# Cross-attention and routed FFN: rework of the batch-end handshakes around the output projection, the residual load and the x1 store

A Trainium2 kernel in raw Bass, reviewed for correctness before it was run.

## The reference

~~~python
import numpy as np
import jax
import jax.numpy as jnp
def _softmax(x, axis=-1):
    return jax.nn.softmax(x, axis=axis)
def _gelu(x):
    return jax.nn.gelu(x, approximate=True)
def _silu(x):
    return jax.nn.silu(x)
def _sigmoid(x):
    return jax.nn.sigmoid(x)
def _layernorm(x, axis=-1, eps=1e-05):
    m = jnp.mean(x, axis=axis, keepdims=True)
    v = jnp.var(x, axis=axis, keepdims=True)
    return (x - m) / jnp.sqrt(v + eps)
def _scatter_add(tgt, idx, src, axis=0):
    return tgt.at[idx].add(src)
def _segment_sum(src, seg, n):
    return jax.ops.segment_sum(src, seg, n)
kernel_name = 'mk_xattn_ffn_d1_seqx_r4_284fc3'
def setup_inputs(seed: int=0):
    np.random.seed(seed)
    _w = jnp.asarray
    def _rec_inputs():
        import jax
        import jax.numpy as jnp
        _rk = jax.random.key(seed)
        x = 0.002226 + 0.9996 * jax.random.normal(jax.random.fold_in(_rk, 1), (8, 256, 256), jnp.float32)
        _lenS = 256 - jax.random.randint(jax.random.fold_in(_rk, 7), (8,), 0, max(1, 256 // 4) + 1, jnp.int32)
        _lenS2 = 120 - jax.random.randint(jax.random.fold_in(_rk, 8), (8,), 0, max(1, 120 // 4) + 1, jnp.int32)
        _ctx_1024P = jax.random.normal(jax.random.fold_in(_rk, 11), (8, 16, 256), jnp.float32)
        _ctx_1024c = jax.random.dirichlet(jax.random.fold_in(_rk, 511), 0.3 * jnp.ones((16,), jnp.float32), (8, 120))
        _ctx_1024t = jnp.einsum('bsk,bkd->bsd', _ctx_1024c, _ctx_1024P)
        _ctx_1024t = _ctx_1024t * jax.lax.rsqrt(jnp.mean(jnp.square(_ctx_1024t)) + 1e-12) * 0.953939
        ctx_1024 = -0.000125008 + 0.999885 * (_ctx_1024t + 0.3 * jax.random.normal(jax.random.fold_in(_rk, 611), (8, 120, 256), jnp.float32))
        return (x, ctx_1024)
    x, ctx_1024 = _rec_inputs()
    def _L0_xattn_setup():
        import jax, jax.numpy as jnp
        import numpy as np
        EPS = 1e-05
        def layer_norm(x, g, b):
            mu = jnp.mean(x, axis=-1, keepdims=True)
            var = jnp.var(x, axis=-1, keepdims=True)
            return (x - mu) * jax.lax.rsqrt(var + EPS) * g + b
        key = jax.random.key(seed)
        ks = jax.random.split(key, 8)
        dim, heads, dim_head = (256, 16, 64)
        inner = heads * dim_head
        b, n, m = (8, 1024, 64)
        s = dim ** (-0.5)
        return {'x': jax.random.normal(ks[0], (b, n, dim), jnp.float32), 'latents': jax.random.normal(ks[1], (b, m, dim), jnp.float32), 'ln_m_g': jnp.ones((dim,), jnp.float32), 'ln_m_b': jnp.zeros((dim,), jnp.float32), 'ln_l_g': jnp.ones((dim,), jnp.float32), 'ln_l_b': jnp.zeros((dim,), jnp.float32), 'Wq': jax.random.normal(ks[2], (dim, inner), jnp.float32) * s, 'Wkv': jax.random.normal(ks[3], (dim, 2 * inner), jnp.float32) * s, 'Wout': jax.random.normal(ks[4], (inner, dim), jnp.float32) * s}
    _L0_xattn_all = _L0_xattn_setup()
    _L0_xattn_in = {k: v for k, v in _L0_xattn_all.items() if k in ('ln_m_g', 'ln_m_b', 'ln_l_g', 'ln_l_b', 'Wq', 'Wkv', 'Wout')}
    del _L0_xattn_all
    def _L0_ffn_setup():
        import jax, jax.numpy as jnp
        import numpy as np
        TOP_K = 2
        key = jax.random.key(seed)
        ks = jax.random.split(key, 5)
        B, T, D, F, E = (4, 512, 256, 1024, 8)
        s = 0.02
        return {'x': jax.random.normal(ks[0], (B, T, D), jnp.float32), 'gate_w': jax.random.normal(ks[1], (D, E), jnp.float32) * s, 'w1': jax.random.normal(ks[2], (E, D, F), jnp.float32) * s, 'w3': jax.random.normal(ks[3], (E, D, F), jnp.float32) * s, 'w2': jax.random.normal(ks[4], (E, F, D), jnp.float32) * s}
    _L0_ffn_all = _L0_ffn_setup()
    _L0_ffn_in = {k: v for k, v in _L0_ffn_all.items() if k in ('gate_w', 'w1', 'w3', 'w2')}
    del _L0_ffn_all
    return {'x': x, 'ctx_1024': ctx_1024, 'L0_xattn_ln_m_g': _L0_xattn_in['ln_m_g'], 'L0_xattn_ln_m_b': _L0_xattn_in['ln_m_b'], 'L0_xattn_ln_l_g': _L0_xattn_in['ln_l_g'], 'L0_xattn_ln_l_b': _L0_xattn_in['ln_l_b'], 'L0_xattn_Wq': _L0_xattn_in['Wq'], 'L0_xattn_Wkv': _L0_xattn_in['Wkv'], 'L0_xattn_Wout': _L0_xattn_in['Wout'], 'L0_ffn_gate_w': _L0_ffn_in['gate_w'], 'L0_ffn_w1': _L0_ffn_in['w1'], 'L0_ffn_w3': _L0_ffn_in['w3'], 'L0_ffn_w2': _L0_ffn_in['w2']}
def reference(x, ctx_1024, L0_xattn_ln_m_g, L0_xattn_ln_m_b, L0_xattn_ln_l_g, L0_xattn_ln_l_b, L0_xattn_Wq, L0_xattn_Wkv, L0_xattn_Wout, L0_ffn_gate_w, L0_ffn_w1, L0_ffn_w3, L0_ffn_w2):
    import jax
    import jax.numpy as jnp
    def _L0_xattn_ref(x, latents, ln_m_g, ln_m_b, ln_l_g, ln_l_b, Wq, Wkv, Wout):
        import jax, jax.numpy as jnp
        import numpy as np
        EPS = 1e-05
        def layer_norm(x, g, b):
            mu = jnp.mean(x, axis=-1, keepdims=True)
            var = jnp.var(x, axis=-1, keepdims=True)
            return (x - mu) * jax.lax.rsqrt(var + EPS) * g + b
        heads, dim_head = (16, 64)
        scale = dim_head ** (-0.5)
        x = layer_norm(x, ln_m_g, ln_m_b)
        lat = layer_norm(latents, ln_l_g, ln_l_b)
        b, m, _ = lat.shape
        q = lat @ Wq
        kv_input = jnp.concatenate([x, lat], axis=1)
        kv = kv_input @ Wkv
        k, v = jnp.split(kv, 2, axis=-1)
        def split_heads(t):
            return t.reshape(t.shape[0], t.shape[1], heads, dim_head).transpose(0, 2, 1, 3)
        q, k, v = (split_heads(q), split_heads(k), split_heads(v))
        dots = jnp.einsum('bhid,bhjd->bhij', q, k) * scale
        attn = jax.nn.softmax(dots, axis=-1)
        out = jnp.einsum('bhij,bhjd->bhid', attn, v)
        out = out.transpose(0, 2, 1, 3).reshape(b, m, heads * dim_head)
        return out @ Wout
    def _L0_ffn_ref(x, gate_w, w1, w3, w2):
        import jax, jax.numpy as jnp
        import numpy as np
        TOP_K = 2
        logits = jnp.einsum('btd,de->bte', x, gate_w)
        probs = jax.nn.softmax(logits, axis=-1)
        expert_weights, expert_indices = jax.lax.top_k(probs, TOP_K)
        expert_weights = expert_weights / expert_weights.sum(-1, keepdims=True)
        E = w1.shape[0]
        out = jnp.zeros_like(x)
        for i in range(E):
            wi = jnp.where(expert_indices == i, expert_weights, 0.0).sum(-1)
            h = jax.nn.silu(jnp.einsum('btd,df->btf', x, w1[i])) * jnp.einsum('btd,df->btf', x, w3[i])
            out = out + jnp.einsum('btf,fd->btd', h, w2[i]) * wi[..., None]
        return out
    x = x + _L0_xattn_ref(ctx_1024, _layernorm(x, axis=-1), L0_xattn_ln_m_g, L0_xattn_ln_m_b, L0_xattn_ln_l_g, L0_xattn_ln_l_b, L0_xattn_Wq, L0_xattn_Wkv, L0_xattn_Wout)
    x = x + _L0_ffn_ref(_layernorm(x, axis=-1), L0_ffn_gate_w, L0_ffn_w1, L0_ffn_w3, L0_ffn_w2)
    return x
_drawn_inputs = setup_inputs
def setup_inputs(seed=0):
    import zlib
    import numpy as np
    out = dict(_drawn_inputs(seed))
    spreads = {'L0_xattn_ln_m_g': (1.0, 0.2),
     'L0_xattn_ln_m_b': (0.0, 0.1),
     'L0_xattn_ln_l_g': (1.0, 0.2),
     'L0_xattn_ln_l_b': (0.0, 0.1)}
    factors = {'L0_ffn_gate_w': 8.467}
    for name, (base, spread) in spreads.items():
        noise = np.random.default_rng([zlib.crc32(name.encode()), seed]).standard_normal(out[name].shape)
        drawn = base * np.exp(spread * noise) if base else spread * noise
        out[name] = jnp.asarray(drawn.astype(out[name].dtype))
    for name, factor in factors.items():
        out[name] = (out[name] * factor).astype(out[name].dtype)
    return out
~~~

## The kernel before

This version passed the check below.

Parts that the change does not touch are left out, as marked.

~~~python
import concourse.bass as bass
from concourse import mybir
from contextlib import ExitStack
def cross_attention_then_routed_ffn(
    nc: bass.Bass,
    x: bass.AP,
    context: bass.AP,
    ln_m_g: bass.AP,
    ln_m_b: bass.AP,
    ln_l_g: bass.AP,
    ln_l_b: bass.AP,
    Wq: bass.AP,
    Wkv: bass.AP,
    Wout: bass.AP,
    gate_w: bass.AP,
    w1: bass.AP,
    w3: bass.AP,
    w2: bass.AP,
    out: bass.AP,
):
    fp32, fp32r, bf16 = mybir.dt.float32, mybir.dt.float32r, mybir.dt.bfloat16
    i32, u32 = mybir.dt.int32, mybir.dt.uint32
    ALU = mybir.AluOpType
    ACT = mybir.ActivationFunctionType
    AX = mybir.AxisListType.X
    P = 128
    B, NQ, D = x.shape
    NCTX = context.shape[1]
    NKV = NCTX + NQ
    INNER = Wq.shape[1]
    DH = 64
    PAIRS = INNER // P
    DC = D // P
    QC = NQ // P
    KC = -(-NKV // P)
    KROWS = [min(P, NKV - P * c) for c in range(KC)]
    LNT = 1 + QC
    TPP = 2 * QC
    SCALE = DH ** -0.5
    HALF = INNER // 2
    EPS = 1e-5
    TOK = B * NQ // P
    E, _, F = w1.shape
    FC = F // P
    FH = F // 2
    TILES = (2 * B * NQ + E * P) // P
    SLOTS = TILES * P
    assert TILES % 2 == 0 and QC == 2 and DC == 2 and KC == 3 and PAIRS == 8
    PIECES = 6
    PW = DC * F // 2
    W3AT, W2AT, WCOLS = DC * F, 2 * DC * F, 2 * DC * F + FC * D
    x1_dram = nc.dram_tensor("x1_scratch", (TOK * P, D), fp32, kind="Internal").ap()
    xs_dram = nc.dram_tensor("slot_rows", (SLOTS, D), fp32, kind="Internal").ap()
    ys_dram = nc.dram_tensor("slot_outputs", (SLOTS, D), fp32, kind="Internal").ap()
    stack = ExitStack()
    sems = {}
    def sem(name):
        if name not in sems:
            sems[name] = stack.enter_context(nc.semaphore(name))
        return sems[name]
    with stack:
        def sb(name, shape, dt, ctx=stack):
            return ctx.enter_context(nc.sbuf_tensor(name, shape, dt))
# ... lines 64 to 78 left out
        wv_s = sb("wv_s", [P, 2, DC, INNER], fp32r, attn)
        wo_s = sb("wo_s", [P, 2, PAIRS, D], fp32r, attn)
        qT = sb("qT", [P, 2, 2, NQ], fp32r, attn)
        kT = sb("kT", [P, 2, 2, NKV], fp32r, attn)
# ... lines 83 to 102 left out
        W = sb("W", [P, 2, 2, WCOLS], fp32r)
# ... lines 104 to 134 left out
        banks = [stack.enter_context(nc.psum_tensor(f"bank{n}", [P, 512], fp32)) for n in range(8)]
        PROJ, SCORE, TRANS, ACC, HEADS = banks[0:2], banks[2:4], banks[4:6], banks[6], banks[7]
        def wait(eng, s, value):
            if not (isinstance(value, int) and value <= 0):
                eng.wait_ge(s, value)
        def split_product(outp, stationary, moving, first, last, **kw):
            for n, (a, b) in enumerate(((0, 0), (0, 1), (1, 0))):
                ins = nc.tensor.matmul(outp, stationary(a), moving(b), start=first and n == 0,
                                       stop=last and n == 2, **kw)
            return ins
        ITEMS = [["q", "k"] for _ in range(PAIRS)]
# ... lines 146 to 148 left out
        OFFSET = [sum(len(i) for i in ITEMS[:q]) for q in range(PAIRS + 1)]
        AHEAD = DC + 2 + KC
        assert OFFSET[PAIRS] % 2 == 0
        def step_items(b, q):
            b, q = b + q // PAIRS, q % PAIRS
            found = []
            for n, what in enumerate(ITEMS[q]):
                ahead = what[0] == "x" or what[:2] == ("v", 0) or (q == PAIRS - 1 and what in ("q", "k"))
                if not (isinstance(b, int) and b + ahead >= B):
                    found.append((b * OFFSET[PAIRS] + (AHEAD + OFFSET[q] + n), (AHEAD + OFFSET[q] + n) % 2,
                                  what, b + 1 if ahead else b))
            return found
        FIRST_X = [(d, d % 2, ("x", 0, d), 0) for d in range(DC)]
        FIRST_QKV = [(DC + n, (DC + n) % 2, what, 0) for n, what in enumerate(["q", "k"] + [("v", 0, c) for c in range(KC)])]
        def steps(eng, step):
            step(0, 0)
            step(0, 1)
            with eng.Fori(0, B - 1) as b:
                for q in range(2, PAIRS + 2):
                    step(b, q)
            for q in range(2, PAIRS + 2):
                step(B - 1, q)
        def stage_on(b, q, lag):
            return not (isinstance(b, int) and not 0 <= b * PAIRS + q - lag < B * PAIRS)
        def tile_steps(eng, step):
            for t in range(3):
# ... lines 175 to 180 left out
        def tile_on(t):
            return not (isinstance(t, int) and not 0 <= t < TILES)
        xin_loaded, xin_free = sem("xin_loaded"), sem("xin_free")
        xres_loaded, x1_stored = sem("xres_loaded"), sem("x1_stored")
        small_loaded, stage_loaded = sem("small_loaded"), sem("stage_loaded")
        w_hi, w_ready = sem("w_hi"), sem("w_ready")
        consts, turns_taken = sem("consts"), sem("turns_taken")
        prep_step, fin_step, route_step = sem("prep_step"), sem("fin_step"), sem("route_step")
        z_ready, affine_done, kvT_ready = sem("z_ready"), sem("affine_done"), sem("kvT_ready")
        proj_done, proj_free = sem("proj_done"), sem("proj_free")
        qk_hi, qk_ready, v_ready = sem("qk_hi"), sem("qk_ready"), sem("v_ready")
        scores_done, max_done, exp_done = sem("scores_done"), sem("max_done"), sem("exp_done")
        trans_done, pt_act, pt_dve, av_done = sem("trans_done"), sem("pt_act"), sem("pt_dve"), sem("av_done")
        rinv_done, o_ready = sem("rinv_done"), sem("o_ready")
        oT_done, oT_hi, oT_ready, wout_done = sem("oT_done"), sem("oT_hi"), sem("oT_ready"), sem("wout_done")
        x1_ready, xn_ready = sem("x1_ready"), sem("xn_ready")
        raw_loaded, raw_hi, pieces_ready = [sem(f"raw_loaded{n}") for n in range(2)], sem("raw_hi"), sem("pieces_ready")
        zero_set, xs_zeroed, scattered = sem("zero_set"), sem("xs_zeroed"), sem("scattered")
        xnT_done, xnT_ready, gates_done, lg_done = sem("xnT_done"), sem("xnT_ready"), sem("gates_done"), sem("lg_done")
        gate_exp, routed, both_ready, ranks_done = sem("gate_exp"), sem("routed"), sem("both_ready"), sem("ranks_done")
        xg_loaded, xg_trans, xg_hi, xg_ready = [sem(f"xg_loaded{n}") for n in range(2)], sem("xg_trans"), sem("xg_hi"), sem("xg_ready")
        h_done, silu_done, g_done = sem("h_done"), sem("silu_done"), sem("g_done")
        gT_done, gT_hi, gT_ready = sem("gT_done"), sem("gT_hi"), sem("gT_ready")
        y_done, y_copied, y_stored = sem("y_done"), sem("y_copied"), [sem(f"y_stored{n}") for n in range(2)]
        yk_gathered, xf_loaded, half_sum, out_ready, out_stored = (
            [sem(f"yk_gathered{n}") for n in range(4)], [sem(f"xf_loaded{n}") for n in range(4)], sem("half_sum"),
            sem("out_ready"), [sem(f"out_stored{n}") for n in range(4)])
        block = stack.enter_context(nc.Block())
        x_rows = x.rearrange("b (c p) d -> b p c d", p=P)
        x1_rows = x1_dram.rearrange("(b c p) d -> b p c d", p=P, c=QC)
        xs_rows = xs_dram.rearrange("(t p) d -> t p d", p=P)
        ys_rows = ys_dram.rearrange("(t p) d -> t p d", p=P)
        out_rows = out.rearrange("b (c p) d -> (b c) p d", p=P)
        x1_tiles = x1_dram.rearrange("(t p) d -> t p d", p=P)
        def zero_fill_source():
            return zero[:, :].rearrange("p (o d) -> p o d", o=1).broadcast_to([P, TILES, D])
        @block.sync
        def _(sp):
            def load_xin(b):
                wait(sp, xin_free, b)
                sp.dma_start(xin[0:NCTX, 0, :], context[b]).then_inc(xin_loaded, 16)
                sp.dma_start(xin[:, 1:LNT, :], x_rows[b]).then_inc(xin_loaded, 16)
            def load_xres(b):
                wait(sp, x1_ready, b)
                sp.dma_start(xres[:, :, :], x_rows[b]).then_inc(xres_loaded, 16)
            def store_x1(b):
                sp.wait_ge(x1_ready, b + 1)
                sp.dma_start(x1_rows[b], x1[:, :, :]).then_inc(x1_stored, 16)
            sp.wait_ge(consts, 1)
            load_xin(0)
            sp.dma_start(stage[:, 0, :].rearrange("p (c n) -> p c n", c=DC),
                         Wkv[:, 0:INNER].rearrange("(c p) n -> p c n", p=P)).then_inc(stage_loaded, 16)
            sp.dma_start(stage[:, 1, :].rearrange("p (c n) -> p c n", c=DC),
                         Wq.rearrange("(c p) n -> p c n", p=P)).then_inc(stage_loaded, 16)
            sp.dma_start(stage[:, 2, :].rearrange("p (c n) -> p c n", c=DC),
                         Wkv[:, INNER:2 * INNER].rearrange("(c p) n -> p c n", p=P)).then_inc(stage_loaded, 16)
            sp.dma_start(stage[:, 3, :].rearrange("p (c n) -> p c n", c=PAIRS),
                         Wout.rearrange("(c p) n -> p c n", p=P)).then_inc(stage_loaded, 16)
            for n, vector in enumerate((ln_m_g, ln_m_b, ln_l_g, ln_l_b)):
                sp.dma_start(affine[:, n, :], vector.rearrange("(c p) -> p c", p=P), allow_slow_non_contiguous=True).then_inc(small_loaded, 16)
            sp.dma_start(gate_sb[:, :, :], gate_w.rearrange("(c p) e -> p c e", p=P)).then_inc(small_loaded, 16)
            load_xres(0)
            with sp.Fori(0, B - 1) as b:
                load_xin(b + 1)
                store_x1(b)
                load_xres(b + 1)
            store_x1(B - 1)
            sp.wait_ge(zero_set, 1)
            sp.dma_start(xs_dram.rearrange("(t p) d -> p t d", p=P), zero_fill_source()).then_inc(xs_zeroed, 16)
            def load_slots(t, par):
                if tile_on(t):
                    wait(sp, xg_trans, t - 1)
                    sp.dma_start(xg[:, par, :], xs_rows[t]).then_inc(xg_loaded[par], 16)
            def store_y(t, par):
                sp.wait_ge(y_copied, t + 1)
                sp.dma_start(ys_rows[t], y_sb[:, par, :]).then_inc(y_stored[par], 16)
            sp.wait_ge(scattered, 32 * TOK)
            load_slots(0, 0)
            load_slots(1, 1)
            def step(t, par):
                load_slots(t + 2 if not isinstance(t, int) or t + 2 < TILES else TILES, par)
                if not isinstance(t, int) or t >= 1:
                    store_y(t - 1, 1 - par)
            step(0, 0)
# ... lines 265 to 279 left out
            for s in out_stored:
                sp.wait_ge(s, 16 * TOK // 4)
            sp.wait_ge(x1_stored, 16 * B)
        @block.gpsimd
        def _(pool):
# ... lines 285 to 290 left out
            def load_piece(e, n):
                if n < 2 * DC:
                    src = (w1, w3)[n // DC][e, (n % DC) * P:(n % DC + 1) * P, :]
                    dst = raw[:, n % 2, :]
                else:
                    src = w2[e, (n - 2 * DC) * FH:(n - 2 * DC + 1) * FH, :].rearrange("(c p) d -> p c d", p=P)
                    dst = raw[:, n % 2, :].rearrange("p (c d) -> p c d", d=D)
# ... lines 298 to 312 left out
            def split_kvT(b):
                for d in range(DC):
                    pool.wait_ge(affine_done, 2 * DC * b + 2 * (d + 1))
                    pool.sem_inc(turns_taken, 1)
                    nc.gpsimd.tensor_copy(kvT[:, 0, d, :], kvT_f[:, d, :]).then_inc(kvT_ready, 1)
                    pool.wait_ge(kvT_ready, 2 * DC * b + 2 * d + 1)
                    nc.gpsimd.tensor_tensor(kvT[:, 1, d, :], kvT_f[:, d, :], kvT[:, 0, d, :],
                                            ALU.subtract).then_inc(kvT_ready, 1)
            split_kvT(0)
            pool.wait_ge(w_ready, 4)
            split_expert(0)
            with pool.Fori(1, B) as b:
# ... lines 325 to 332 left out
                                    pattern=[[1, P]], channel_multiplier=-1).then_inc(consts, 1)
            nc.gpsimd.affine_select(out=before[:, :, :], in_=before[:, :, :], compare_op=ALU.is_gt, fill=0.0,
                                    base=0, pattern=[[1, E], [-1, E]], channel_multiplier=0).then_inc(consts, 1)
            pool.wait_ge(xs_zeroed, 16)
            pool.wait_ge(routed, 1)
            for i in range(TOK):
                for k in range(2):
                    nc.gpsimd.indirect_dma_start(
                        out=xs_dram, out_offset=bass.IndirectOffsetOnAxis(ap=slot_of[:, k, i:i + 1], axis=0),
                        in_=xn_all[:, i, :], in_offset=None).then_inc(scattered, 16)
            for e in range(1, E):
                if e >= 2:
                    start = pool.value_load(first_tile[0:1, e - 1:e], min_val=0, max_val=TILES)
                    pool.wait_ge(y_done, start)
                    pool.sem_inc(turns_taken, 1)
                split_expert(e)
            for s in y_stored:
                pool.wait_ge(s, 16 * TILES // 2)
            for i in range(TOK):
                wait(pool, out_ready, i - 3)
                for k in range(2):
                    nc.gpsimd.indirect_dma_start(
                        out=yk[:, i % 4, k, :], out_offset=None, in_=ys_dram,
                        in_offset=bass.IndirectOffsetOnAxis(ap=slot_of[:, k, i:i + 1], axis=0)).then_inc(yk_gathered[i % 4], 16)
        @block.scalar
        def _(act):
            def q_or_k_hi(n, bank, what, x_pair, par):
                act.wait_ge(proj_done, n + 1)
                if what == "q":
                    nc.scalar.activation(qT[:, par, 0, :], PROJ[bank][:, 0:NQ], ACT.Copy, scale=SCALE).then_inc(qk_hi, 1)
                else:
                    nc.scalar.activation(kT[:, par, 0, :], PROJ[bank][:, 0:NKV], ACT.Copy).then_inc(qk_hi, 1)
            for n, w in enumerate((wk_s, wq_s, wv_s, wo_s)):
                act.wait_ge(stage_loaded, 16 * 4 if n == 3 else 16 * 4)
                nc.scalar.activation(w[:, 0, :, :], stage[:, n, :].rearrange("p (c m) -> p c m", c=w.shape[2]),
                                     ACT.Copy).then_inc(w_hi, 1)
            for item in FIRST_QKV[0:2]:
                q_or_k_hi(*item[:3], 0, 0)
            act.wait_ge(consts, 4)
            def step(b, q):
                s = b * PAIRS + q
                if stage_on(b, q, 2):
                    act.wait_ge(oT_done, s - 1)
                    wait(act, wout_done, s - 2)
                    nc.scalar.activation(oT[:, 0, :], HEADS[:, QC * P:2 * QC * P], ACT.Copy).then_inc(oT_hi, 1)
                if stage_on(b, q, -1):
                    wait(act, scores_done, TPP * s)
                    for item in step_items(b, q)[0:2]:
                        q_or_k_hi(*item[:3], s, (q + 1) % 2)
                for j in range(TPP):
                    if stage_on(b, q, 0):
                        t = s * TPP + j
                        act.wait_ge(max_done, t + 1)
                        wait(act, trans_done, t - 7)
                        nc.scalar.activation(probs[:, q % 2, j, 0:NKV], SCORE[j % 2][:, 0:NKV], ACT.Exp,
                                             bias=negmax[:, q % 2, j:j + 1],
                                             accum_out=rowsum[:, q % 2, j:j + 1]).then_inc(exp_done, 1)
                    if stage_on(b, q, 1) and j % 2 == 0:
                        t = (s - 1) * TPP + j
                        act.wait_ge(trans_done, t + 1)
                        wait(act, av_done, t - 3)
                        nc.scalar.activation(probsT[:, j, :, :], TRANS[0][:, 0:KC * P].rearrange("p (c n) -> p c n", c=KC),
                                             ACT.Copy).then_inc(pt_act, 1)
            steps(act, step)
            act.wait_ge(lg_done, 1)
            nc.scalar.activation(ex[:, :, :], lg[:, :, :], ACT.Exp).then_inc(gate_exp, 1)
            def xg_split(t, par):
                act.wait_ge(xg_trans, t + 1)
                wait(act, h_done, 4 * (t - 1))
                nc.scalar.activation(xgT[:, par, 0, :, :], HEADS[:, 0:D].rearrange("p (c n) -> p c n", c=DC),
                                     ACT.Copy).then_inc(xg_hi, 1)
            xg_split(0, 0)
            def tile_step(t, par, u):
                if tile_on(t + 1):
                    xg_split(t + 1, 1 - par)
                if tile_on(t - 1):
                    for half in range(2):
                        act.wait_ge(gT_done, 2 * (t - 1) + half + 1)
                        wait(act, y_done, t - 1)
                        nc.scalar.activation(gT[:, 0, 4 * half:4 * half + 4, :],
                                             banks[4 + half][:, :].rearrange("p (c n) -> p c n", c=4),
                                             ACT.Copy).then_inc(gT_hi, 1)
                if tile_on(t):
                    for half in range(2):
                        act.wait_ge(h_done, 4 * t + 2 * half + 1)
                        wait(act, g_done, 2 * (t - 1) + half + 1)
                        nc.scalar.activation(act_h[:, half, :], banks[2 * half][:, :], ACT.Silu).then_inc(silu_done, 1)
            tile_steps(act, tile_step)
        @block.vector
        def _(dve):
# ... lines 423 to 434 left out
                for _ in range(3):
                    link(nc.vector.scalar_tensor_tensor(t, y, -0.5, y, ALU.mult, ALU.mult))
                    link(nc.vector.tensor_tensor(t, t, ve, ALU.mult))
                    link(nc.vector.scalar_tensor_tensor(y, t, 1.5, y, ALU.add, ALU.mult))
            def moments(link, tiles):
                for n, tile in enumerate(tiles):
                    ins = nc.vector.bn_stats(stats[:, n, :], tile)
                link(ins)
                dve.sem_inc(turns_taken, 1)
                for n in range(len(tiles)):
                    ins = nc.vector.bn_aggr(mv[:, n, :], stats[:, n, :])
                link(ins)
            def normalise(outp, inp, n):
                return nc.vector.tensor_scalar(outp, inp, mv[:, n, 0:1], rstd[:, n:n + 1], ALU.subtract, ALU.mult)
            RSQRT, PREP, FIN = 12, 2 * (2 + 12) + 1, 2 + 12
            def prepare(b):
                link, at = chain(prep_step, b * PREP)
                dve.wait_ge(xin_loaded, 32 * (b + 1))
                moments(link, [xin[:, n, :] for n in range(LNT)])
                rsqrt(link, LNT)
                for n in range(LNT):
                    ins = normalise(z[:, n, :], xin[:, n, :], n)
                ins.then_inc(xin_free, 1)
                dve.wait_ge(xin_free, b + 1)
                moments(link, [z[:, n, :] for n in range(1, LNT)])
                rsqrt(link, QC)
                for n in range(QC):
                    ins = normalise(z[:, 1 + n, :], z[:, 1 + n, :], n)
                    if n == 0:
                        link(ins)
                ins.then_inc(z_ready, 1)
                assert at[0] == PREP
            def finish_batch(b):
                dve.wait_ge(wout_done, PAIRS * (b + 1))
                dve.wait_ge(xres_loaded, 16 * (b + 1))
                wait(dve, x1_stored, 16 * b)
                nc.vector.tensor_tensor(x1[:, :, :], ACC[:, :].rearrange("p (c d) -> p c d", c=QC), xres[:, :, :],
                                        ALU.add).then_inc(x1_ready, 1)
                dve.wait_ge(x1_ready, b + 1)
                link, at = chain(fin_step, b * FIN)
                moments(link, [x1[:, n, :] for n in range(QC)])
                rsqrt(link, QC)
                for n in range(QC):
                    normalise(xn_all[:, b * QC + n, :], x1[:, n, :], n).then_inc(xn_ready, 1)
                assert at[0] == FIN
            def evacuate(n, bank, what, b, pair, par):
                src = PROJ[bank]
                if what == "q":
                    dve.wait_ge(qk_hi, 2 * pair + 1)
                    nc.vector.scalar_tensor_tensor(qT[:, par, 1, :], src[:, 0:NQ], SCALE, qT[:, par, 0, :],
                                                   ALU.mult, ALU.subtract).then_inc(qk_ready, 1)
                    dve.wait_ge(qk_ready, 2 * pair + 1)
                elif what == "k":
                    dve.wait_ge(qk_hi, 2 * pair + 2)
                    nc.vector.tensor_tensor(kT[:, par, 1, :], src[:, 0:NKV], kT[:, par, 0, :],
                                            ALU.subtract).then_inc(qk_ready, 1)
                    dve.wait_ge(qk_ready, 2 * pair + 2)
                elif what[0] == "x":
                    d = what[2]
                    dve.wait_ge(proj_done, n + 1)
                    wait(dve, kvT_ready, 2 * DC * b)
                    for lo, hi, g in ((0, NCTX, 0), (NCTX, NKV, 2)):
                        nc.vector.tensor_scalar(kvT_f[:, d, lo:hi], src[:, lo:hi], affine[:, g, d:d + 1],
                                                affine[:, g + 1, d:d + 1], ALU.mult, ALU.add).then_inc(affine_done, 1)
                    dve.wait_ge(affine_done, 2 * DC * b + 2 * (d + 1))
                else:
                    half, c = what[1], what[2]
                    dve.wait_ge(proj_done, n + 1)
                    nc.vector.tensor_copy(v_sb[0:KROWS[c], c, half * HALF:(half + 1) * HALF],
                                          src[0:KROWS[c], :]).then_inc(v_ready, 1)
                    dve.wait_ge(v_ready, 2 * KC * b + KC * half + c + 1)
                nc.vector.sem_inc(proj_free, 1)
            prepare(0)
            dve.wait_ge(small_loaded, 16 * 5)
            for item in FIRST_X:
                evacuate(*item, 0, 0)
            for n, w in enumerate((wk_s, wq_s, wv_s, wo_s)):
                dve.wait_ge(w_hi, n + 1)
                nc.vector.tensor_tensor(w[:, 1, :, :], stage[:, n, :].rearrange("p (c m) -> p c m", c=w.shape[2]),
                                        w[:, 0, :, :], ALU.subtract).then_inc(w_ready, 1)
            for item in FIRST_QKV:
                evacuate(*item, 0, 0)
            def heads_out(s, par):
                dve.wait_ge(exp_done, TPP * (s + 1))
                wait(dve, o_ready, s)
                nc.vector.reciprocal(rinv[:, :], rowsum[:, par, :]).then_inc(rinv_done, 1)
                dve.wait_ge(rinv_done, s + 1)
                dve.wait_ge(av_done, TPP * (s + 1))
                wait(dve, oT_done, s)
                nc.vector.tensor_tensor(o_sb[:, :, :].rearrange("p c (h d) -> p (c h) d", h=2),
                                        HEADS[:, 0:QC * P].rearrange("p (j d) -> p j d", d=DH),
                                        rinv[:, :].rearrange("p (j o) -> p j o", o=1).broadcast_to([P, TPP, DH]),
                                        ALU.mult).then_inc(o_ready, 1)
            def step(b, q):
                s = b * PAIRS + q
                items = step_items(b, q)
                if stage_on(b, q, 2):
                    dve.wait_ge(oT_hi, s - 1)
                    nc.vector.tensor_tensor(oT[:, 1, :], HEADS[:, QC * P:2 * QC * P], oT[:, 0, :],
                                            ALU.subtract).then_inc(oT_ready, 1)
                for item in items:
                    if item[2] in ("q", "k"):
                        evacuate(*item, s + 1, (q + 1) % 2)
                for j in range(TPP):
                    if stage_on(b, q, 0):
                        dve.wait_ge(scores_done, s * TPP + j + 1)
                        nc.vector.tensor_reduce(negmax[:, q % 2, j:j + 1], SCORE[j % 2][:, 0:NKV], AX, ALU.max,
                                                negate=True).then_inc(max_done, 1)
                    if stage_on(b, q, 1) and j % 2 == 1:
                        t = (s - 1) * TPP + j
                        dve.wait_ge(trans_done, t + 1)
# ... lines 546 to 550 left out
                for item in items:
                    if item[2] not in ("q", "k"):
                        evacuate(*item, 0, 0)
                if q == 3 and not (isinstance(b, int) and b == B - 1):
                    prepare(b + 1)
                if q == PAIRS + 1:
                    finish_batch(b)
            steps(dve, step)
# ... lines 559 to 577 left out
            TE = [P, TOK, E]
# ... lines 579 to 659 left out
                x_i = xf[:, i % 4, :]
                v.scalar_tensor_tensor(x_i, yk[:, i % 4, 0, :], w_top[:, 0, i:i + 1], x_i,
                                       ALU.mult, ALU.add).then_inc(half_sum, 1)
                dve.wait_ge(half_sum, i + 1)
                v.scalar_tensor_tensor(x_i, yk[:, i % 4, 1, :], w_top[:, 1, i:i + 1], x_i,
                                       ALU.mult, ALU.add).then_inc(out_ready, 1)
        @block.tensor
        def _(pe):
            T = nc.tensor
            def project(n, bank, what, b, pair_in_batch):
                wait(pe, proj_free, n - 1)
                if what in ("q", "k"):
                    w, lo = (wq_s, NCTX) if what == "q" else (wk_s, 0)
                    cols = slice(pair_in_batch * P, (pair_in_batch + 1) * P)
                    for d in range(DC):
                        ins = split_product(PROJ[bank][:, 0:NKV - lo], lambda a: w[:, a, d, cols],
                                            lambda a: kvT[:, a, d, lo:NKV], d == 0, d == DC - 1)
                elif what[0] == "x":
                    d = what[2]
                    pe.wait_ge(z_ready, b + 1)
                    for n_tile in range(LNT):
                        rows = NCTX if n_tile == 0 else P
                        at = 0 if n_tile == 0 else NCTX + (n_tile - 1) * P
                        ins = T.transpose(PROJ[bank][:, at:at + rows], z[0:rows, n_tile, d * P:(d + 1) * P],
                                          ident[0:rows, 0:rows])
                else:
                    half, c = what[1], what[2]
                    rows = slice(c * P, c * P + KROWS[c])
                    for d in range(DC):
                        ins = split_product(PROJ[bank][0:KROWS[c], :], lambda a: kvT[:, a, d, rows],
                                            lambda a: wv_s[:, a, d, half * HALF:(half + 1) * HALF],
                                            d == 0, d == DC - 1)
                ins.then_inc(proj_done, 1)
            pe.wait_ge(consts, 3)
            for item in FIRST_X:
                project(*item, 0)
            pe.wait_ge(kvT_ready, 2 * DC)
            for item in FIRST_QKV:
                pe.wait_ge(w_ready, 2 if item[2] in ("q", "k") else 3)
                project(*item, 0)
            def scores(b, q, j):
                s = b * PAIRS + q
                t = s * TPP + j
                c, h, par = j // 2, j % 2, q % 2
                if j == 0:
                    pe.wait_ge(qk_ready, 2 * (s + 1))
                wait(pe, exp_done, t - 1)
                rows = slice(h * DH, (h + 1) * DH)
                split_product(SCORE[j % 2][:, 0:NKV], lambda a: qT[rows, par, a, c * P:(c + 1) * P],
                              lambda a: kT[rows, par, a, :], True, True).then_inc(scores_done, 1)
            def transpose_probs(b, q, j):
                s = b * PAIRS + q
                pe.wait_ge(exp_done, s * TPP + j + 1)
                wait(pe, (pt_act, pt_dve)[j % 2], 2 * s + j // 2)
                for c in range(KC):
                    ins = T.transpose(TRANS[j % 2][:, c * P:(c + 1) * P], probs[:, q % 2, j, c * P:(c + 1) * P],
                                      ident[:, :])
                ins.then_inc(trans_done, 1)
            def probs_times_v(b, q, j):
                s = b * PAIRS + q
                bb, p = b + q // PAIRS, q % PAIRS
                h = j % 2
                if j == 0:
                    wait(pe, oT_ready, s)
                    pe.wait_ge(v_ready, 2 * KC * bb + (KC if p < PAIRS // 2 else 2 * KC))
                pe.wait_ge((pt_act, pt_dve)[j % 2], 2 * s + j // 2 + 1)
                cols = slice(p * P + h * DH, p * P + (h + 1) * DH)
                for c in range(KC):
                    ins = T.matmul(HEADS[:, j * DH:(j + 1) * DH], probsT[0:KROWS[c], j, c, :], v_sb[0:KROWS[c], c, cols],
                                   start=c == 0, stop=c == KC - 1)
                ins.then_inc(av_done, 1)
            def transpose_heads(s):
                pe.wait_ge(o_ready, s + 1)
                for c in range(QC):
                    ins = T.transpose(HEADS[:, (QC + c) * P:(QC + c + 1) * P], o_sb[:, c, :], ident[:, :])
                ins.then_inc(oT_done, 1)
            def output_projection(b, q):
                s = b * PAIRS + q
                bb, p = b + q // PAIRS, q % PAIRS
                pe.wait_ge(oT_ready, s + 1)
                if p == 0:
                    wait(pe, x1_ready, bb)
                for c in range(QC):
                    ins = split_product(ACC[:, c * D:(c + 1) * D], lambda a: oT[:, a, c * P:(c + 1) * P],
                                        lambda a: wo_s[:, a, p, :], p == 0 and c == 0, p == PAIRS - 1 and c == QC - 1,
                                        skip_group_check=True)
                ins.then_inc(wout_done, 1)
            def step(b, q):
                s = b * PAIRS + q
                now, prev, last = stage_on(b, q, 0), stage_on(b, q, 1), stage_on(b, q, 2)
                items = step_items(b, q)
                if last:
                    transpose_heads(s - 2)
                for item in items:
                    if item[2] in ("q", "k"):
                        project(*item, (q + 1) % PAIRS)
                        if q % PAIRS == PAIRS - 1:
                            pass
                for j in range(TPP):
                    if now:
                        scores(b, q, j)
                    if prev:
                        transpose_probs(b, q - 1, j)
                        if j >= 1:
                            probs_times_v(b, q - 1, j - 1)
                    if last and j == 2:
                        if isinstance(b, int) and b == 0 and q == 2:
                            pe.wait_ge(w_ready, 4)
                        output_projection(b, q - 2)
                if prev:
                    probs_times_v(b, q - 1, TPP - 1)
                for item in items:
                    if item[2] not in ("q", "k"):
                        project(*item, 0)
                        if item[2] == ("x", 0, DC - 1):
                            pe.wait_ge(kvT_ready, 2 * DC * item[3] + 2 * DC)
            pe_steps_ready = pe.wait_ge(w_ready, 4)
            steps(pe, step)
            pe.wait_ge(xn_ready, TOK)
            def gate(i):
                for d in range(DC):
                    ins = T.matmul(SCORE[0][:, i * E:(i + 1) * E], xnT[:, i % 2, d, :], gate_sb[:, d, :],
                                   start=d == 0, stop=d == DC - 1)
                ins.then_inc(gates_done, 1)
            for i in range(TOK):
                wait(pe, xnT_ready, i - 1)
                for d in range(DC):
                    ins = T.transpose(PROJ[i % 2][:, d * P:(d + 1) * P], xn_all[:, i, d * P:(d + 1) * P], ident[:, :])
                ins.then_inc(xnT_done, 1)
                if i >= 1:
                    pe.wait_ge(xnT_ready, i)
                    gate(i - 1)
            pe.wait_ge(xnT_ready, TOK)
            gate(TOK - 1)
            pe.wait_ge(both_ready, 1)
            cols = both[:, :, :].rearrange("p i e -> p (i e)")
            T.matmul(SCORE[1][:, 0:TOK * E], tri[:, :], cols, start=True, stop=False, skip_group_check=True)
            for k in range(1, TOK):
                ins = T.matmul(SCORE[1][:, k * E:TOK * E], ones[:, :], cols[:, 0:(TOK - k) * E], start=False,
                               stop=k == TOK - 1, skip_group_check=True)
            ins.then_inc(ranks_done, 1)
            for i in range(TOK):
                ins = T.matmul(SCORE[1][:, TOK * E:(TOK + 1) * E], ones[:, :], both[:, i, :], start=False,
                               stop=i == TOK - 1, skip_group_check=True)
            ins.then_inc(ranks_done, 1)
            pe.wait_ge(routed, 1)
            def transpose_slots(t, par, u):
                pe.wait_ge(xg_loaded[par], 16 * (u + 1))
                wait(pe, xg_ready, t)
                for d in range(DC):
                    ins = T.transpose(HEADS[:, d * P:(d + 1) * P], xg[:, par, d * P:(d + 1) * P], ident[:, :])
                ins.then_inc(xg_trans, 1)
            def hidden(t, par, w):
                for half in range(2):
                    for m in range(2):
                        if m == 0:
                            wait(pe, silu_done, 2 * (t - 1) + half + 1)
                        else:
                            wait(pe, g_done, 2 * (t - 1) + half + 1)
                        for d in range(DC):
# ... lines 820 to 855 left out
_INPUTS = ["x", "ctx_1024", "L0_xattn_ln_m_g", "L0_xattn_ln_m_b", "L0_xattn_ln_l_g", "L0_xattn_ln_l_b", "L0_xattn_Wq",
           "L0_xattn_Wkv", "L0_xattn_Wout", "L0_ffn_gate_w", "L0_ffn_w1", "L0_ffn_w3", "L0_ffn_w2"]
def kernel(**inputs):
# ... lines 859 to 863 left out
    for name in _INPUTS:
        a = np.ascontiguousarray(inputs[name])
        arrays[f"in_{name}"] = a
        args.append(nc.dram_tensor(f"in_{name}", a.shape, mybir.dt.from_np(a.dtype), kind="ExternalInput").ap())
    shape = arrays["in_x"].shape
    args.append(nc.dram_tensor("out", shape, mybir.dt.float32, kind="ExternalOutput").ap())
# ... lines 870 to 873 left out
~~~

## The change

The change tidies the synchronisation at the end of each attention batch. Two semaphores, `x1_ready` and `wout_done`, get one increment at the start from the engine that owns them, and every wait on them is raised by one, so that no loop trip waits for a count of zero. The Vector engine's own wait for the previous x1 store is dropped. The residual load now waits for that store instead, and the Vector engine already waits for the residual load. A dead wait, some dead lines and a redundant conditional expression are removed as well.

~~~diff
--- before.py
+++ after.py
@@ -220,12 +220,13 @@
                 wait(sp, xin_free, b)
                 sp.dma_start(xin[0:NCTX, 0, :], context[b]).then_inc(xin_loaded, 16)
                 sp.dma_start(xin[:, 1:LNT, :], x_rows[b]).then_inc(xin_loaded, 16)
             def load_xres(b):
-                wait(sp, x1_ready, b)
+                if not isinstance(b, int):
+                    sp.wait_ge(x1_stored, 16 * b)
                 sp.dma_start(xres[:, :, :], x_rows[b]).then_inc(xres_loaded, 16)
             def store_x1(b):
-                sp.wait_ge(x1_ready, b + 1)
+                sp.wait_ge(x1_ready, 1 + b + 1)
                 sp.dma_start(x1_rows[b], x1[:, :, :]).then_inc(x1_stored, 16)
             sp.wait_ge(consts, 1)
             load_xin(0)
             sp.dma_start(stage[:, 0, :].rearrange("p (c n) -> p c n", c=DC),
@@ -362,9 +363,9 @@
                     nc.scalar.activation(qT[:, par, 0, :], PROJ[bank][:, 0:NQ], ACT.Copy, scale=SCALE).then_inc(qk_hi, 1)
                 else:
                     nc.scalar.activation(kT[:, par, 0, :], PROJ[bank][:, 0:NKV], ACT.Copy).then_inc(qk_hi, 1)
             for n, w in enumerate((wk_s, wq_s, wv_s, wo_s)):
-                act.wait_ge(stage_loaded, 16 * 4 if n == 3 else 16 * 4)
+                act.wait_ge(stage_loaded, 16 * 4)
                 nc.scalar.activation(w[:, 0, :, :], stage[:, n, :].rearrange("p (c m) -> p c m", c=w.shape[2]),
                                      ACT.Copy).then_inc(w_hi, 1)
             for item in FIRST_QKV[0:2]:
                 q_or_k_hi(*item[:3], 0, 0)
@@ -372,9 +373,9 @@
             def step(b, q):
                 s = b * PAIRS + q
                 if stage_on(b, q, 2):
                     act.wait_ge(oT_done, s - 1)
-                    wait(act, wout_done, s - 2)
+                    act.wait_ge(wout_done, 1 + s - 2)
                     nc.scalar.activation(oT[:, 0, :], HEADS[:, QC * P:2 * QC * P], ACT.Copy).then_inc(oT_hi, 1)
                 if stage_on(b, q, -1):
                     wait(act, scores_done, TPP * s)
                     for item in step_items(b, q)[0:2]:
@@ -464,14 +465,13 @@
                         link(ins)
                 ins.then_inc(z_ready, 1)
                 assert at[0] == PREP
             def finish_batch(b):
-                dve.wait_ge(wout_done, PAIRS * (b + 1))
+                dve.wait_ge(wout_done, 1 + PAIRS * (b + 1))
                 dve.wait_ge(xres_loaded, 16 * (b + 1))
-                wait(dve, x1_stored, 16 * b)
                 nc.vector.tensor_tensor(x1[:, :, :], ACC[:, :].rearrange("p (c d) -> p c d", c=QC), xres[:, :, :],
                                         ALU.add).then_inc(x1_ready, 1)
-                dve.wait_ge(x1_ready, b + 1)
+                dve.wait_ge(x1_ready, 1 + b + 1)
                 link, at = chain(fin_step, b * FIN)
                 moments(link, [x1[:, n, :] for n in range(QC)])
                 rsqrt(link, QC)
                 for n in range(QC):
@@ -503,8 +503,9 @@
                     nc.vector.tensor_copy(v_sb[0:KROWS[c], c, half * HALF:(half + 1) * HALF],
                                           src[0:KROWS[c], :]).then_inc(v_ready, 1)
                     dve.wait_ge(v_ready, 2 * KC * b + KC * half + c + 1)
                 nc.vector.sem_inc(proj_free, 1)
+            dve.sem_inc(x1_ready, 1)
             prepare(0)
             dve.wait_ge(small_loaded, 16 * 5)
             for item in FIRST_X:
                 evacuate(*item, 0, 0)
@@ -689,8 +690,9 @@
                         ins = split_product(PROJ[bank][0:KROWS[c], :], lambda a: kvT[:, a, d, rows],
                                             lambda a: wv_s[:, a, d, half * HALF:(half + 1) * HALF],
                                             d == 0, d == DC - 1)
                 ins.then_inc(proj_done, 1)
+            pe.sem_inc(wout_done, 1)
             pe.wait_ge(consts, 3)
             for item in FIRST_X:
                 project(*item, 0)
             pe.wait_ge(kvT_ready, 2 * DC)
@@ -737,9 +739,9 @@
                 s = b * PAIRS + q
                 bb, p = b + q // PAIRS, q % PAIRS
                 pe.wait_ge(oT_ready, s + 1)
                 if p == 0:
-                    wait(pe, x1_ready, bb)
+                    pe.wait_ge(x1_ready, 1 + bb)
                 for c in range(QC):
                     ins = split_product(ACC[:, c * D:(c + 1) * D], lambda a: oT[:, a, c * P:(c + 1) * P],
                                         lambda a: wo_s[:, a, p, :], p == 0 and c == 0, p == PAIRS - 1 and c == QC - 1,
                                         skip_group_check=True)
@@ -752,29 +754,25 @@
                     transpose_heads(s - 2)
                 for item in items:
                     if item[2] in ("q", "k"):
                         project(*item, (q + 1) % PAIRS)
-                        if q % PAIRS == PAIRS - 1:
-                            pass
                 for j in range(TPP):
                     if now:
                         scores(b, q, j)
                     if prev:
                         transpose_probs(b, q - 1, j)
                         if j >= 1:
                             probs_times_v(b, q - 1, j - 1)
                     if last and j == 2:
-                        if isinstance(b, int) and b == 0 and q == 2:
-                            pe.wait_ge(w_ready, 4)
                         output_projection(b, q - 2)
                 if prev:
                     probs_times_v(b, q - 1, TPP - 1)
                 for item in items:
                     if item[2] not in ("q", "k"):
                         project(*item, 0)
                         if item[2] == ("x", 0, DC - 1):
                             pe.wait_ge(kvT_ready, 2 * DC * item[3] + 2 * DC)
-            pe_steps_ready = pe.wait_ge(w_ready, 4)
+            pe.wait_ge(w_ready, 4)
             steps(pe, step)
             pe.wait_ge(xn_ready, TOK)
             def gate(i):
                 for d in range(DC):
~~~

## The check

The check is the build for the chip, then a run in the instruction-level simulator with its race detector on. The run must end, and the outputs must be finite and agree with the reference within bounds. The ways it can end:

A. it passes
B. a data race: two accesses to the same memory (SBUF, PSUM or DRAM) that nothing orders, a PSUM bank conflict among them
C. a semaphore race: a wait that different increments can meet, or an increment or clear that is not ordered with a wait and can change what the wait sees
D. deadlock or hang: instructions wait on each other for ever, whether the build finds the cycle, the simulator stops, or the run times out
E. NaN or inf turns up in an output or on the way
F. wrong values: finite, but they differ from the reference by more than the check allows
G. a read of memory that was never written or still holds another tile's data, or an access out of bounds
H. the build refuses the kernel: no space, an operand or instruction that the hardware rules do not allow, or a check of the builder such as low-precision accumulation
I. the chip stops the program with an error

## The review, before the run

**`x1_ready` counts.** The writers are `dve.sem_inc(x1_ready, 1)` before `prepare(0)` and one increment per `finish_batch`. The value is 1 at the start, b + 2 after batch b, and 9 at the end with B = 8.
- `store_x1(b)` waits for `1 + b + 1` = b + 2. The last call, with b = 7, waits for 9, which is reached.
- The wait inside `finish_batch` is also b + 2 and follows its own increment. A wait left at b + 1 would have passed early, but this one was raised.
- `output_projection` waits for `1 + bb` when p == 0. At bb = 0 the initial increment meets it. At bb ≥ 1 it needs `finish_batch(bb - 1)`, so ACC is not restarted before it has been read.

**`wout_done` counts.** The writers are `pe.sem_inc(wout_done, 1)` and one increment per pair, 64 in all, so the final value is 65.
- ScalarE waits for `1 + s - 2` before it rewrites `oT[:, 0]`. At s = 2 this is 1. At general s it means s - 2 projections done, that is pairs 0 to s - 3, which were the last readers of oT. The largest s is 65, so the wait is 64.
- `finish_batch(b)` waits for `1 + PAIRS * (b + 1)`: 9 at b = 0 and 65 at b = 7. Both are exact.

**Mixed increments on one semaphore.** Each semaphore is raised by one engine only. Its `sem_inc` stands ahead of every instruction that raises the same semaphore later, so it takes effect before they are dispatched. The PSUM page of the Trainium skill warns that a trailing sequencer increment is no completion signal. Here the increment leads and announces no data. A wait for 1 cannot be met by a later increment: `finish_batch(0)` needs eight projections, and the first projection needs `oT_ready`, which follows ScalarE's own wait.

**x1 overwritten while its store is in flight.** This place deserves the least trust, because `wait(dve, x1_stored, 16 * b)` is gone. The replacement path is as follows.
- In trip b, SP runs `store_x1(b)`, then `load_xres(b + 1)`, which waits for `x1_stored` at 16·(b + 1) before it issues the load.
- The load raises `xres_loaded` to 16·(b + 2).
- `finish_batch(b + 1)` waits for exactly that with `dve.wait_ge(xres_loaded, 16 * (b + 1))` evaluated at b + 1.

So the store has finished reading x1 before the Vector engine writes it. Trips b = 0 to 6 cover batches 1 to 7, and batch 0 has no earlier store. Only one store and one residual load are in flight at a time, so neither count is ambiguous.

**xres overwritten while being read.** `load_xres` lost its `x1_ready` wait. The `store_x1(b)` just before it on SP waits for b + 2, which the addition reading xres signals. The only integer call is `load_xres(0)`, which needs no wait. In the loop `b + 1` is not an integer, so the new wait is emitted.

**Deadlock.** SP now pauses for its own store, which depends on nothing further. `load_xin(b + 1)` still precedes `store_x1(b)`, so `prepare(b + 1)` at q == 3 gets its data before `finish_batch(b)`. Both initial increments are issued before their engines' attention work.

**Removed lines.** The `w_ready` wait inside the step required an integer b == 0 with q == 2. `steps` makes that call only with a loop value, so the branch never ran. `pe.wait_ge(w_ready, 4)` remains before `steps`. The simplified `stage_loaded` wait had 64 in both branches.

**Consumers outside the attention part.** The final `x1_stored` count is unchanged at 16·B. The effective meaning of every `x1_ready` and `wout_done` wait is unchanged, so later reuse of memory is ordered as before.

**Build and numerics.** `1 + bb` and `1 + PAIRS * (b + 1)` put an integer on the left of a loop value. The old code does this with multiplication (`16 * b`), so addition should also work. No arithmetic, shape, dtype or PSUM group changes.

A 92%, B 2%, C 2%, D 2%, E 0.3%, F 0.4%, G 0.3%, H 0.8%, I 0.2%.

Forecast: A.

## The result

The version passed the check.

## Which parts matter

Each of these was run through the same check:

- the change without its part at lines 224 to 227 (from `wait(sp, x1_ready, b)`) of the kernel before: read memory that it had not written, or went out of bounds ("RuntimeError: Attempt to read data for sbuf tensor x1 (id: 32) accessed memory that's uninitialized")
- the change without its part at lines 366 to 376 (from `act.wait_ge(stage_loaded, 16 * 4 if n == 3 else 16 * 4)`) of the kernel before: passed the check
- the change without its part at lines 468 to 507 (from `dve.wait_ge(wout_done, PAIRS * (b + 1))`) of the kernel before: deadlocked ("DeadlockException: Deadlock detected! / simulate(): machine quiescent with 18 timeline(s) still parked — deadlock: /   core 0 I-1859: parked on SemWait { wait: SyncWait { sync_type: semaphore, id: 121, ant_name: Some("scores_done"), wait_mode: sem_ge_reg, wait_value: None, wait_reg: Some("DVE_tmp_1856") }, receive_overhead_ns: 7 }")

## Why

**The store of x1 (`store_x1`).** With `dve.sem_inc(x1_ready, 1)` before `prepare(0)`, `x1_ready` is 1 from the start and b + 2 after `finish_batch(b)`. `sp.wait_ge(x1_ready, 1 + b + 1)` asks for exactly b + 2, and 9 for the last batch. The slip here is the old b + 1, which the initial increment alone meets at b = 0. The run without the part at lines 224 to 227 shows it: the read of `x1` was reported as uninitialized.

**The first output projection.** `pe.wait_ge(x1_ready, 1 + bb)` needs 1 at bb = 0, and only the initial increment can give it.

The part at lines 468 to 507 holds that increment, and without it the run deadlocked. Counting it out at b = 0, q = 2, the Tensor engine issues `scores` for j = 0 to 2 and then stops in `output_projection(b, q - 2)`, ahead of `scores` for j = 3. In the same step the Vector engine asks for `scores_done` at 2·4 + 3 + 1 = 12 and has 11. The increment that would release the Tensor engine is in `finish_batch(0)`, later in the Vector engine's stream. The printed message names a Vector register wait on `scores_done`, which fits. Only one of the 18 parked timelines is printed.

**x1 written again while its store runs.** The dropped `wait(dve, x1_stored, 16 * b)` is replaced by a chain. SP waits for `x1_stored` at 16·(b + 1) before the load for batch b + 1, and `dve.wait_ge(xres_loaded, 16 * (b + 1))`, taken at b + 1, waits for that load. The full version passed with the race detector on, so this order was accepted. No run isolates it. The run without the new `load_xres` stopped on the early store, so it says nothing of the chain. Dropping both the old and the new `x1_stored` wait, with the store's wait kept at b + 2, was not run.

**xres loaded again while it is read.** In the loop `store_x1(b)` stands before `load_xres(b + 1)` on SP. Its wait for b + 2 is met by the addition that reads xres. Swapping the two calls was not run.

**`wout_done`.** It starts at 1 and ends at 65. `finish_batch` waits for 9 after the first batch and 65 after the last, with all eight projections of its batch counted. The old value with the initial increment would let it read ACC after seven. That alone was not run, since the part that holds it also holds the missing increment.

**ScalarE's wait before oT.** Without the part at lines 366 to 376 the old `s - 2` stayed, one projection weaker, and the check passed. The code explains it. The line above waits for `oT_done` at s - 1, signalled by `transpose_heads(s - 2)`, which the Tensor engine issues in step s. Its projection of pair s - 3 is issued in step s - 1, and the TensorE page of the Trainium skill says matmuls complete in program order. So `oT_done` already covers the last read of oT, and the raised wait is tidy rather than needed.

The initial `wout_done` increment, the raised wait in `output_projection` and the deleted `w_ready` lines were not run separately.

## On a chip

The new x1 order rests on full DMA counts of 16 on `x1_stored` and `xres_loaded`, each with one transfer in flight by the code, and the DMA page of the Trainium skill says that only the full count means all data has landed. The two leading `sem_inc` calls announce no data, so the code asks no completion signal of them. Nothing shown measures this version on a chip.

## The review in hindsight

The forecast was right. The deciding step was to follow the dropped `x1_stored` wait through SP: the store, then the residual load that waits for it, then the Vector engine's existing `xres_loaded` wait, with counts for batches 1 to 7. Counting the initial increments against each raised wait closed the rest. The remark that a wait left at b + 1 "would have passed early", made of the Vector engine's own wait, is the mechanism that the run without the SP part showed on the store.

One gap is real but did not affect the letter. The review checked ScalarE's `1 + s - 2` only for its count and did not see that the `oT_done` wait on the line above, with the Tensor engine's order, already covers it. The run with the old wait passed. The line "The effective meaning of every `x1_ready` and `wout_done` wait is unchanged" is also slightly loose, since the wait in `load_xres` was replaced by one on another semaphore.

## What to carry to other kernels

When a semaphore gets an initial increment, list every wait on it and raise each by one together with the increment: here a store left at the old count read memory that was never written, and raised waits without the increment deadlocked. When a wait is dropped, write out the chain that replaces it, engine by engine with counts, up to a wait that the writer itself performs. A wait that proves harmless when weakened may be covered by another one, so look for the one that carries the order before trusting either.
